# A change to a kernel

A Trainium2 kernel in raw Bass. Each change is traced through the code before it is run; then its result is given, and at the end why.

## The inputs

From the reference program:

~~~python
kernel_name = 'mk_gnn_ffn_d2_gnn_r32_3b1503'
~~~

The reference program's inputs, by name, type and shape:

~~~text
x: float32 [3125, 256]
src: int32 [53125]
dst: int32 [53125]
L0_gnn_W1: float32 [256, 256]
L0_gnn_a1_src: float32 [4, 64]
L0_gnn_a1_dst: float32 [4, 64]
L0_gnn_W2: float32 [256, 256]
L0_gnn_a2_src: float32 [1, 256]
L0_gnn_a2_dst: float32 [1, 256]
L0_ffn_gate_w: float32 [256, 16]
L0_ffn_gate_b: float32 [16]
L0_ffn_w1: float32 [16, 256, 512]
L0_ffn_b1: float32 [16, 512]
L0_ffn_w2: float32 [16, 512, 256]
L0_ffn_b2: float32 [16, 256]
L0_ffn_gamma: float32 [256]
L0_ffn_beta: float32 [256]
L1_gnn_W_qkv: float32 [256, 768]
L1_gnn_b_qkv: float32 [768]
L1_gnn_W_out: float32 [256, 256]
L1_gnn_b_out: float32 [256]
L1_ffn_Wr: float32 [256, 8]
L1_ffn_br: float32 [8]
L1_ffn_ln_g: float32 [8, 256]
L1_ffn_ln_b: float32 [8, 256]
L1_ffn_W1: float32 [8, 256, 1024]
L1_ffn_b1: float32 [8, 1024]
L1_ffn_W2: float32 [8, 1024, 256]
L1_ffn_b2: float32 [8, 256]
~~~

## The kernel

This version passes the check below. Parts that the changes do not touch are left out, as marked.

~~~python
from contextlib import ExitStack, contextmanager
import numpy as np
import concourse.bass as bass
from concourse import mybir
F32 = mybir.dt.float32
I32 = mybir.dt.int32
ALU = mybir.AluOpType
ACT = mybir.ActivationFunctionType
AX = mybir.AxisListType.X
N, D, E = 3125, 256, 53125
W = 125
NW = N // W
NV = NW + 1
NT = E // W
G = 10
NB = 46
NP = NB * G
# ... lines 18 to 33 left out
ATT = [dict(H=4, ROW=260), dict(H=1, ROW=257), dict(H=8, ROW=512)]
def build(nc, t):
    with ExitStack() as top:
        def sb(name, shape, dt=F32, stack=top):
            return stack.enter_context(nc.sbuf_tensor(name, shape, dt))
        sems = [[]]
        def sem(name):
            sems[-1].append(nc.alloc_semaphore(name=name))
            return sems[-1][-1]
        def gather_sem(name):
            return top.enter_context(nc.semaphore(name))
# ... lines 45 to 63 left out
        head_tab = [nc.dram_tensor(f"head_tab{l}", (NP, D + 2 * ATT[l]["H"]), F32).ap() for l in range(3)]
        xn_tab = [nc.dram_tensor(f"xn_tab{f}", (N, D), F32).ap() for f in range(2)]
        y_tab = [nc.dram_tensor(f"y_tab{f}", (2 * N + 128 * FFN[f]["NBLK"], D), F32).ap() for f in range(2)]
# ... lines 67 to 69 left out
        ones = sb("ones", [128, 128])
        iota_row = sb("iota_row", [128, 128])
        iota_col = sb("iota_col", [128, 1])
        iota_neg = sb("iota_neg", [128, 1])
        mcode = sb("mcode", [W, NP])
# ... lines 75 to 86 left out
        def mm(*args, **kw):
            return nc.tensor.matmul(*args, **kw)
# ... lines 89 to 97 left out
        with phase() as ph:
            def ps(name, shape):
                return ph.enter_context(nc.psum_tensor(name, shape, F32))
# ... lines 101 to 146 left out
            block = ph.enter_context(nc.Block())
# ... lines 148 to 160 left out
            def _(pool):
                g.memset(ones[:], 1.0).then_inc(s_const, 1)
                pool.wait_ge(s_const, 1)
                g.affine_select(out=ident[:], in_=ones[:], compare_op=ALU.is_equal, fill=0.0, base=0,
                                pattern=[[-1, 128]], channel_multiplier=1).then_inc(s_const, 1)
                g.iota(iota_row[:], pattern=[[1, 128]], base=0, channel_multiplier=0,
                       allow_small_or_imprecise_dtypes=True).then_inc(s_const, 1)
                g.iota(iota_col[:], pattern=[[1, 1]], base=0, channel_multiplier=1,
                       allow_small_or_imprecise_dtypes=True).then_inc(s_const, 1)
                g.iota(tnum[:], pattern=[[1, NT]], base=0, channel_multiplier=0,
                       allow_small_or_imprecise_dtypes=True).then_inc(s_const, 1)
                g.iota(bnum[:], pattern=[[PQ, PC]], base=0, channel_multiplier=1,
                       allow_small_or_imprecise_dtypes=True).then_inc(s_const, 1)
                pool.wait_ge(s_tb, 1)
                for c in range(PC):
                    g.indirect_dma_start(out=er_i[:, c, :], out_offset=None, in_=t["edges"],
                                         in_offset=bass.IndirectOffsetOnAxis(ap=tb_i[:, c:c + 1], axis=0)
# ... lines 178 to 180 left out
            def _(pe):
                pe.wait_ge(s_const, 6)
                pe.wait_ge(s_stair, 1)
                for k in range(2):
                    last = mm(p_b[:, k, 0:NT], ones[0:1, 0:PQ], stair[0:1, k, :], start=True, stop=True)
                last.then_inc(s_bc, 1)
                pe.wait_ge(s_rows, 1)
                for c in range(PC):
# ... lines 189 to 192 left out
                    last = mm(p_h[:, c * PQ:(c + 1) * PQ], hdst[:, c:c + 1].to_broadcast([PQ, 8]),
# ... lines 194 to 201 left out
            def _(dve):
# ... lines 203 to 211 left out
                vd(v.tensor_scalar(low[:], ends[:], MAGIC, None, ALU.subtract))
                vd(v.tensor_tensor(span[:], low[0:1, 1, :], low[0:1, 0, :], ALU.subtract))
                vd(v.tensor_tensor_scan(out=stair[0:1, 0, :], data0=span[:], data1=zrow[:], initial=0.0,
                                        op0=ALU.add, op1=ALU.add))
                vd(v.tensor_tensor(stair[0:1, 0, :], stair[0:1, 0, :], span[:], ALU.subtract))
# ... lines 217 to 230 left out
                vd(v.tensor_tensor(wb[:], wb[:], bfirst[:], ALU.subtract))
# ... lines 232 to 241 left out
                vd(v.tensor_tensor(dl[:], dst, w125[:].unsqueeze(2).to_broadcast([PQ, PC, W]), ALU.subtract))
# ... lines 243 to 260 left out
                v.tensor_copy(mcode[:], p_t[0][:, 0:NP])
# ... lines 262 to 276 left out
        def window_stats(src, w):
            v.bn_stats(stats[:, bass.ds(w, 1), :].rearrange("p a b -> p (a b)"),
                       src[:, bass.ds(w, 1), :].rearrange("p a b -> p (a b)"))
        def norm_moments(dve, s_var, s_std):
            v.drain()
            v.tensor_tensor(mean[:], stats[:, :, 1], stats[:, :, 4], ALU.add)
            v.tensor_tensor(lt[0][:], stats[:, :, 1], stats[:, :, 4], ALU.subtract)
# ... lines 284 to 292 left out
        def norm_apply(dve, src, dst):
            with dve.Fori(0, 2) as i:
                for k in range(NV // 2):
                    w = i * (NV // 2) + k
                    v.tensor_scalar(dst[:, bass.ds(w, 1), :].rearrange("p a b -> p (a b)"),
                                    src[:, bass.ds(w, 1), :].rearrange("p a b -> p (a b)"),
                                    mean[:, bass.ds(w, 1)], rstd[:, bass.ds(w, 1)],
                                    ALU.subtract, ALU.mult)
# ... lines 301 to 306 left out
        def project(name, src, cols, loads, wt, emit, norm=False, dve_first=None, pe_first=None,
                    rows=None, row_dram=None, frees=None, fetch=None, normed=None):
            nb = (cols + 511) // 512
            with phase() as ph:
# ... lines 311 to 313 left out
                p_tr = [ph.enter_context(nc.psum_tensor(f"{name}p_tr{k}", [128, 512], F32)) for k in range(2)]
                p_o = [ph.enter_context(nc.psum_tensor(f"{name}p_o{k}", [128, 512 * nb], F32)) for k in range(2)]
# ... lines 316 to 323 left out
                block = ph.enter_context(nc.Block())
                @block.sync
                def _(sp):
# ... lines 327 to 333 left out
                    if rows is not None:
                        for k in range(2):
                            sp.sem_inc(s_row[k], 16)
                        with sp.Fori(0, NV // 2) as i:
                            for k in range(2):
                                sp.wait_ge(s_emit, i * 2 + k + 3)
                                sp.dma_start(row_dram[bass.ds(i * (2 * W) + k * W, W), :],
                                             rows[k][:]).then_inc(s_row[k], 16)
# ... lines 342 to 345 left out
                def _(act):
# ... lines 347 to 349 left out
                    def features(j, k, r):
                        act.wait_ge(s_turn, j + 3)
                        act.wait_ge(s_prod, j + 1)
                        a.activation(tr[:, k, :, 0:W],
                                     p_tr[k % 2][:, 0:256].rearrange("p (c w) -> p c w", c=KC)[:, :, 0:W],
                                     ACT.Copy).then_inc(s_feat, 1)
                    over(act, 0, NV, KP, features)
                @block.vector
                def _(dve):
# ... lines 359 to 365 left out
                    def fill(j, k):
                        if k == 3 or not isinstance(j, int):
                            dve.wait_ge(s_turn, j - 1)
                        v.tensor_copy(win[:, k, :], src[:, bass.ds(j, 1), :].rearrange("p a b -> p (a b)")
                                      ).then_inc(s_slot, 1)
                    def take(j, k):
                        if rows is not None:
# ... lines 373 to 384 left out
                def _(pe):
# ... lines 386 to 398 left out
                    def product(j, k):
                        pe.wait_ge(s_feat, j + 3)
                        pe.wait_ge(s_emit, j + 1)
                        for b in range(nb):
                            c0, c1 = b * 512, min(cols, b * 512 + 512)
                            for c in range(KC):
                                last = mm(p_o[k % 2][0:W, c0:c1], tr[:, k, c, 0:W], wt[:, c, c0:c1],
# ... lines 406 to 408 left out
                        turn(j + 2, (k + 2) % KP)
                        product(j, k)
                    turn(0, 0)
                    turn(1, 1)
                    over(pe, 0, NV - 2, KP, step)
                    for j in (NV - 2, NV - 1):
                        product(j, j % KP)
        def edges(l, acc, scale):
            H, RW, dots = ATT[l]["H"], D + 2 * ATT[l]["H"], l == 2
            V0 = D if dots else 0
            GW = V0 + RW
            GH = G * H
            K = 3
            KZ = 1 if dots else 3
            HS = 2 if dots else 1
            NG = G // 2 if dots else 1
            NZ = 2 if dots else 5
            DONE = (3, 5, 6, 8, 8) if dots else (0, 2, 3, 6, 7)
            TURNS = (G, None) if dots else (4, 8)
            name = f"e{l}_"
            with phase() as ph:
                rowbuf = [sb(f"{name}rowbuf{k}", [128, G, GW], F32, ph) for k in range(K)]
                idx = [sb(f"{name}idx{k}", [128, G], I32, ph) for k in range(K)]
                codet = [sb(f"{name}codet{k}", [W, G * W], F32, ph) for k in range(K)]
                gates = [sb(f"{name}gates{k}", [GH, W + 1], F32, ph) for k in range(K)]
                hot = [sb(f"{name}hot{k}", [W, G, W + 1], F32, ph) for k in range(K)]
                zb = [sb(f"{name}zb{k}", [W + 1, G, RW], F32, ph) for k in range(KZ)]
                prod = sb(f"{name}prod", [W, 3, 2 * D], F32, ph) if dots else sb(f"{name}prod", [W, GH], F32, ph)
                sc = sb(f"{name}sc", [W, GH], F32, ph)
                df = sb(f"{name}df", [W, GH], F32, ph)
                fw = sb(f"{name}fw", [GH, W], F32, ph)
                mx = sb(f"{name}mx", [GH, W], F32, ph)
                p_q = [ph.enter_context(nc.psum_tensor(f"{name}p_q{k}", [W, 512], F32)) for k in range(NG)]
# ... lines 442 to 447 stand in the diff
                s_seen = sem(name + "seen")
                s_rows = [gather_sem(f"{name}rows{k}") for k in range(K)]
                s_far = sem(name + "far")
                s_codet = sem(name + "codet")
                s_miss = sem(name + "miss")
                s_hot = sem(name + "hot")
                s_q = sem(name + "q")
                s_mul = sem(name + "mul")
                s_red = sem(name + "red")
                s_sc = sem(name + "sc")
                s_tsc = sem(name + "tsc")
                s_fw = sem(name + "fw")
                s_mx = sem(name + "mx")
                s_tm = sem(name + "tm")
                s_df = sem(name + "df")
                s_w = sem(name + "w")
                s_wv = sem(name + "wv")
                s_z = sem(name + "z")
                s_zb = sem(name + "zb")
                s_acc = sem(name + "acc")
                s_hs = [sem(f"{name}hs{k}") for k in range(KZ * HS)]
                block = ph.enter_context(nc.Block())
                def windows_of(engine, n, count=1):
                    return nc.values_load_multi_w_load_instructions(
                        wtab[0:1, bass.ds(n * G, count * G)], engines=[engine], min_val=0, max_val=NW,
                        skip_runtime_bounds_check_because="the table was made with min(., NW) of values >= 0")[1]
                @block.sync
                def _(sp):
                    def load(n, k, r):
                        sp.wait_ge(s_q, n * NG + NG)
                        sp.dma_start(codet[k][:],
                                     code_tab[bass.ds(n * G, G), :].rearrange("(o g) e -> o (g e)", o=1)
                                     .to_broadcast([W, G * W])).then_inc(s_codes[k], 16)
                        sp.wait_ge(s_mx, n + 1)
                        sp.dma_start(idx[k][:], srcs_tab[bass.ds(n, 1)].rearrange("a p g -> (a p) g")
                                     ).then_inc(s_ld[k], 16)
                        sp.dma_start(gates[k][:],
                                     gate_tab[bass.ds(n * G, G), :].unsqueeze(1)
                                     .to_broadcast([G, H, W + 1])).then_inc(s_ld[k], 16)
                    over(sp, 0, NB, K, load)
                @block.gpsimd
                def _(pool):
                    def gather(n, k, r):
                        pool.wait_ge(s_ld[k], r * 32 + 32)
                        for q in range(G):
                            pool.wait_ge(s_z, n * G + (q + 1))
                            pool.sem_inc(s_go, 1)
                            g.indirect_dma_start(
                                out=rowbuf[k][:, q, 0:ATT[l]["ROW"]], out_offset=None, in_=row_tab[l],
                                in_offset=bass.IndirectOffsetOnAxis(ap=idx[k][:, q:q + 1], axis=0)
                            ).then_inc(s_rows[k], 16)
                    over(pool, 0, NB, K, gather)
                @block.scalar
                def _(act):
                    act.sem_inc(s_zb, NZ)
                    for k in range(KZ * HS):
                        act.sem_inc(s_hs[k], 16)
                    def code_t(n, k, r):
                        act.wait_ge(s_codes[k], r * 16 + 16)
                        a.activation(codet[k][:], codet[k][:], ACT.Abs, bias=iota_neg[0:W, :]).then_inc(s_far, 1)
                        act.wait_ge(s_far, n + 1)
                        a.activation(codet[k][:], codet[k][:], ACT.Relu, scale=-1.0, bias=ones[0:W, 0:1]
                                     ).then_inc(s_codet, 1)
                    def distance(n, k, q):
                        a.activation(hot[k][:, q, :], iota_row[0:W, 0:W + 1], ACT.Abs, scale=-1.0,
                                     bias=mcode[:, bass.ds(n * G + q, 1)]).then_inc(s_miss, 1)
                    def one_hots(n, k):
                        act.wait_ge(s_miss, n * G + G)
                        a.activation(hot[k][:], hot[k][:], ACT.Relu, scale=-1.0, bias=ones[0:W, 0:1]
# ... lines 517 to 525 stand in the diff
                        act.dma_start(head_tab[l][bass.ds(n * G + pairs * part, pairs), :]
                                      .rearrange("(o g) r -> o g r", o=1),
                                      zb[k % KZ][HEAD:HEAD + 1, pairs * part:pairs * (part + 1), :]
                                      ).then_inc(s_hs[part if dots else k], 16)
                    def batch(n, k, r, codes=True, hots=dots, ahead=True):
                        if codes and not dots:
                            code_t(n + 2, *slot(k, r, 2, K))
                        part = G // HS
                        for q in range(G):
                            if q % part == 0:
                                if dots:
                                    act.wait_ge(s_hs[q // part], n * 16 + 16)
                                else:
                                    act.wait_ge(s_hs[k], r * 16 + 16)
# ... lines 540 to 547 stand in the diff
                                distance(n + K, k, q)
                        if dots:
                            if ahead:
                                weigh(n + 1, (k + 1) % K)
                            if codes:
                                code_t(n + 3, *slot(k, r, 3, K))
                            if hots:
                                one_hots(n + K, k)
                        heads(n, k, HS - 1)
                    code_t(0, 0, 0)
                    code_t(1, 1, 0)
                    if dots:
                        for k in range(K):
                            for q in range(G):
                                distance(k, k, q)
                            one_hots(k, k)
                    weigh(0, 0)
                    if dots:
                        code_t(2, *slot(0, 0, 2, K))
                    coded = NB - (3 if dots else 2)
                    over(act, 0, coded, K, batch)
                    for n in range(coded, NB):
                        batch(n, n % K, n // K, codes=False, hots=dots and n + K < NB, ahead=n + 1 < NB)
                    for k in range(KZ * HS):
                        act.wait_ge(s_hs[k], 16 * (1 + len(range(k % KZ, NB, KZ))))
                @block.tensor
# ... lines 574 to 579 stand in the diff
                        if dots:
                            for q in range(NG):
                                if q == 1 and turn is not None:
                                    turn_maxima(turn)
                                pe.wait_ge(s_mul, n * NG + (q + 1))
                                for r in range(2):
                                    last = mm(p_q[q][:, r * D:(r + 1) * D],
                                              codet[k][:, (2 * q + r) * W:(2 * q + r + 1) * W],
                                              z[:, bass.ds(wins[2 * q + r], 1), :].rearrange("p a b -> p (a b)"),
                                              start=True, stop=True)
                                last.then_inc(s_q, 1)
                        else:
                            pe.wait_ge(s_sc, n + 1)
                            for q in range(G):
                                last = mm(p_q[0][:, q * H:(q + 1) * H], codet[k][:, q * W:(q + 1) * W],
                                          dwin[:, bass.ds(wins[q], 1), 0:H].rearrange("p a b -> p (a b)"),
                                          start=True, stop=True)
                            last.then_inc(s_q, 1)
                    def turn_scores(n):
                        pe.wait_ge(s_sc, n + 2)
                        pe.sem_inc(s_seen, 1)
                        nc.tensor.transpose(p_sc, sc[:], ident[0:W, 0:W]).then_inc(s_tsc, 1)
                    def turn_maxima(n):
                        pe.wait_ge(s_mx, n + (1 + K))
                        pe.sem_inc(s_seen, 1)
                        nc.tensor.transpose(p_m, mx[:], ident[0:GH, 0:GH]).then_inc(s_tm, 1)
                    def batch(n, k, r, ahead=True):
                        if ahead:
                            spread(n + 1, (k + 1) % K, turn=n if dots else None)
                        elif dots:
                            turn_maxima(n)
                        pe.wait_ge(s_hot, n * G + G)
                        for q in range(G + 1):
                            if ahead and q == TURNS[0]:
                                turn_scores(n + 1)
                            if ahead and q == TURNS[1]:
                                turn_maxima(n + 1)
                            if q in (0, G // 2):
# ... lines 618 to 623 stand in the diff
                    turn_scores(0)
                    if not dots:
                        turn_maxima(0)
                    over(pe, 0, NB - 1, K, batch)
                    batch(NB - 1, (NB - 1) % K, (NB - 1) // K, ahead=False)
                @block.vector
                def _(dve):
                    v.memset(acc[:], 0.0).then_inc(s_acc, KZ * G)
                    dve.sem_inc(s_mul, NG)
# ... lines 633 to 645 stand in the diff
                        if q >= 3:
                            dve.wait_ge(s_red, n * NG + (q - 2))
                        dve.wait_ge(s_q, n * NG + (q + 1 + K * NG))
                        v.tensor_tensor(prod[:, q % 3, :].rearrange("p (r d) -> p r d", r=2),
                                        rowbuf[k][0:W, 2 * q:2 * q + 2, 0:D],
                                        p_q[q][:].rearrange("p (r d) -> p r d", r=2),
                                        ALU.mult).then_inc(s_mul, 1)
                    def batch(n, k, r, wins=None, ahead=True):
                        def add_before(lo, hi):
                            if wins is not None:
                                for q in range(lo, hi):
                                    add_up(n - 1, (k - 1) % K, q, wins, ahead)
                        dve.wait_ge(s_rows[k], r * (16 * G) + 16 * G)
                        if dots:
                            multiply(n, k, 0)
                            for q in range(NG):
                                if q + 1 < NG:
                                    multiply(n, k, q + 1)
                                dve.wait_ge(s_mul, n * NG + (q + 1 + NG))
                                v.tensor_reduce(sc[:, 2 * H * q:2 * H * (q + 1)],
                                                prod[:, q % 3, :].rearrange("p (h d) -> p h d", d=D // H),
                                                AX, ALU.add).then_inc(s_red, 1)
                                if q > NG - 1 - DONE[0]:
                                    add_before(q - NG + DONE[0], q - NG + DONE[0] + 1)
                            dve.wait_ge(s_red, n * NG + NG)
                            dve.sem_inc(s_sc, 1)
                        else:
                            dve.wait_ge(s_q, n + (1 + K))
                            v.tensor_tensor(prod[:].rearrange("p (g h) -> p g h", h=H),
                                            rowbuf[k][0:W, :, D:D + H],
                                            p_q[0][:, 0:GH].rearrange("p (g h) -> p g h", h=H),
                                            ALU.add).then_inc(s_mul, 1)
                            dve.wait_ge(s_mul, n + 2)
                            v.scalar_tensor_tensor(out=sc[:], in0=prod[:], scalar=0.2, in1=prod[:],
                                                   op0=ALU.mult, op1=ALU.max).then_inc(s_sc, 1)
                        add_before(DONE[0], DONE[1])
                        dve.wait_ge(s_tsc, n + 1)
                        dve.wait_ge(s_ld[k], r * 32 + 32)
                        v.tensor_tensor_scan(out=fw[:], data0=gates[k][:, 0:W], data1=p_sc, initial=FAR,
                                             op0=ALU.add, op1=ALU.max).then_inc(s_fw, 1)
                        add_before(DONE[1], DONE[2])
                        dve.wait_ge(s_fw, n + 1)
                        v.tensor_tensor_scan(out=mx[:, ::-1], data0=gates[k][:, 1:W + 1][:, ::-1],
                                             data1=fw[:, ::-1], initial=FAR,
                                             op0=ALU.add, op1=ALU.max).then_inc(s_mx, 1)
                        add_before(DONE[2], DONE[3])
                        dve.wait_ge(s_tm, n + 1)
                        v.tensor_tensor(df[:], sc[:], p_m, ALU.subtract).then_inc(s_df, 1)
                        v.tensor_tensor(rowbuf[k][0:W, :, V0 + D + H:V0 + RW],
# ... lines 695 to 707 stand in the diff
                    batch(0, 0, 0)
                    turns = (NB - K) // K
                    with dve.Fori(0, turns) as i:
                        wins = windows_of(mybir.EngineType.DVE, i * K, K)
                        for k in range(K):
                            batch(i * K + (k + 1), *slot(0, i, k + 1, K), wins[k * G:(k + 1) * G])
                    for n in range(turns * K + 1, NB):
                        batch(n, n % K, n // K, windows_of(mybir.EngineType.DVE, n - 1), ahead=n - 1 + K < NB)
                    wins = windows_of(mybir.EngineType.DVE, NB - 1)
                    for q in range(G):
                        add_up(NB - 1, (NB - 1) % K, q, wins, False)
        def merge(l, acc, scale, finish):
            H, RW = ATT[l]["H"], D + 2 * ATT[l]["H"]
            name = f"m{l}_"
            with phase() as ph:
                hrows = sb(name + "hrows", [PQ, PC, RW], F32, ph)
                hm = sb(name + "hm", [8, NP], F32, ph)
                hf = sb(name + "hf", [8, NP], F32, ph)
                hr = sb(name + "hr", [PQ, PC, H], F32, ph)
                hx = sb(name + "hx", [PQ, PC, H], F32, ph)
                winof = sb(name + "winof", [PQ, NV], F32, ph)
                oh = sb(name + "oh", [PQ, 2, PC, W], F32, ph)
                acc2 = sb(name + "acc2", [W, NV, RW], F32, ph)
                sm = [sb(f"{name}sm{k}", [W, NW, H], F32, ph) for k in range(5)]
                part = [sb(f"{name}part{k}", [W, 5, D], F32, ph) for k in range(2)]
                p_r = ph.enter_context(nc.psum_tensor(name + "p_r", [8, 512], F32))
                p_c = ph.enter_context(nc.psum_tensor(name + "p_c", [PQ, 512], F32))
                p_w = [ph.enter_context(nc.psum_tensor(f"{name}p_w{k}", [W, 512], F32)) for k in range(2)]
                s_in, s_iota, s_r, s_hm, s_c, s_hx, s_hr, s_hv = [
                    sem(name + n) for n in ("in", "iota", "r", "hm", "c", "hx", "hr", "hv")]
                s_oh = sem(name + "oh")
                s_p = sem(name + "p")
                s_ev = sem(name + "ev")
                s_sh, s_ex = sem(name + "sh"), sem(name + "ex")
                block = ph.enter_context(nc.Block())
# ... lines 743 to 747 left out
                def _(pool):
                    g.iota(winof[:], pattern=[[W, NV]], base=0, channel_multiplier=0,
                           allow_small_or_imprecise_dtypes=True).then_inc(s_iota, 1)
                @block.tensor
                def _(pe):
                    pe.sem_inc(s_p, 2)
                    pe.wait_ge(s_in, 16)
                    for c in range(PC):
                        last = nc.tensor.transpose(p_r[0:H, c * PQ:(c + 1) * PQ], hrows[:, c, D + H:RW],
# ... lines 757 to 764 left out
                    with pe.Fori(0, NV // 2) as i:
                        for k in range(2):
                            pe.wait_ge(s_oh, i * 2 + k + 1)
                            pe.wait_ge(s_ev, i * 2 + k + 1)
                            for c in range(PC):
                                last = mm(p_w[k][:, 0:RW], oh[:, k, c, :], hrows[:, c, :],
# ... lines 771 to 773 left out
                def _(act):
                    act.sem_inc(s_ev, 2)
                    act.wait_ge(s_hx, 1)
                    a.activation(hr[:], hx[:], ACT.Exp, scale=scale).then_inc(s_hr, 1)
                    with act.Fori(0, NV // 2) as i:
                        for k in range(2):
                            act.wait_ge(s_p, i * 2 + k + 3)
                            a.activation(acc2[:, bass.ds(i * 2 + k, 1), :].rearrange("p a b -> p (a b)"),
                                         p_w[k][:, 0:RW], ACT.Copy).then_inc(s_ev, 1)
                    act.wait_ge(s_sh, 1)
                    a.activation(sm[0][:], sm[0][:], ACT.Exp, scale=scale)
                    a.activation(sm[1][:], sm[1][:], ACT.Exp, scale=scale).then_inc(s_ex, 1)
                @block.vector
                def _(dve):
# ... lines 788 to 797 left out
                    v.tensor_tensor(hx[:], hrows[:, :, D + H:RW], top_m, ALU.subtract).then_inc(s_hx, 1)
                    dve.wait_ge(s_hr, 1)
                    v.tensor_tensor(hrows[:, :, D + H:RW], top_m, hfirst[:].unsqueeze(2).to_broadcast([PQ, PC, H]),
# ... lines 801 to 803 left out
                    v.tensor_tensor(body, body, hr[:].unsqueeze(3).to_broadcast([PQ, PC, H, D // H]),
                                    ALU.mult).then_inc(s_hv, 1)
                    dve.wait_ge(s_iota, 1)
                    with dve.Fori(0, NV // 2) as i:
                        for k in range(2):
                            dve.wait_ge(s_p, i * 2 + k + 1)
                            for c in range(PC):
                                last = v.tensor_scalar(oh[:, k, c, :], iota_row[0:PQ, 0:W],
                                                       winof[:, bass.ds(i * 2 + k, 1)], hdst[:, c:c + 1],
# ... lines 813 to 816 left out
                    den1, max1 = acc1[:, :, D:D + H], acc1[:, :, D + H:RW]
                    den2, max2 = ac2[:, :, D:D + H], ac2[:, :, D + H:RW]
# ... lines 819 to 823 left out
                    v.tensor_tensor(sm[0][:], sm[0][:], sm[2][:], ALU.subtract)
                    v.tensor_tensor(sm[1][:], sm[1][:], sm[2][:], ALU.subtract)
# ... lines 826 to 837 left out
                    for c in range(0, NW, 5):
                        for k, ac in enumerate((acc1, ac2)):
                            v.tensor_tensor(part[k][:].rearrange("p w (h d) -> p w h d", h=H),
                                            ac[:, c:c + 5, 0:D].rearrange("p w (h d) -> p w h d", h=H),
                                            sm[k][:, c:c + 5, :].unsqueeze(3).to_broadcast([W, 5, H, D // H]),
# ... lines 843 to 849 left out
        def experts(f):
# ... lines 851 to 853 left out
            with ExitStack() as keep:
# ... lines 855 to 859 left out
                resident = keep.enter_context(ExitStack())
# ... lines 861 to 870 left out
                with phase() as ph:
                    gw = sb(name + "gw", [128, KC, NE], F32, ph)
                    gb = sb(name + "gb", [W, NE], F32, ph)
                    project(name + "g_", z, NE,
                            [(gw[:], t[f"gate_w{f}"].rearrange("(c p) e -> p c e", p=128)),
                             (gb[:], t[f"gate_b{f}"].to_broadcast([W, NE]))], gw,
                            lambda j, k, p: v.tensor_tensor(logit[:, bass.ds(j, 1), :].rearrange("p a b -> p (a b)"),
                                                            p[0:W, 0:NE], gb[:], ALU.add), norm=True,
                            fetch=fetch, normed=keep_rows if f == 0 else None)
                with phase() as ph:
# ... lines 881 to 900 left out
                    p_rank = ph.enter_context(nc.psum_tensor(name + "p_rank", [W, 512], F32))
                    p_col = ph.enter_context(nc.psum_tensor(name + "p_col", [W, 512], F32))
                    p_slot = ph.enter_context(nc.psum_tensor(name + "p_slot", [128, 512], F32))
                    s_const, s_both, s_ranks, s_dd, s_ee, s_var, s_std, s_again, s_hot, s_slot = [
                        sem(name + n) for n in ("const", "both", "ranks", "dd", "ee", "var", "std", "again",
                                                "hot", "slot")]
                    block = ph.enter_context(nc.Block())
                    @block.gpsimd
                    def _(pool):
                        g.iota(order[:], pattern=[[-1, NE]], base=NE, channel_multiplier=0,
                               allow_small_or_imprecise_dtypes=True).then_inc(s_const, 1)
                        g.iota(steps[:], pattern=[[128, NW]], base=0, channel_multiplier=0,
                               allow_small_or_imprecise_dtypes=True).then_inc(s_const, 1)
                        g.iota(bnum[:], pattern=[[1, NBLK]], base=0, channel_multiplier=0,
                               allow_small_or_imprecise_dtypes=True).then_inc(s_const, 1)
                        g.affine_select(out=lower[:], in_=ones[0:W, 0:W], compare_op=ALU.is_ge, fill=0.0, base=-1,
                                        pattern=[[1, W]], channel_multiplier=-1).then_inc(s_const, 1)
                        g.iota(ticket[:], pattern=[[N, 2], [W, NW]], base=1, channel_multiplier=1,
                               allow_small_or_imprecise_dtypes=True).then_inc(s_const, 1)
                        g.iota(spare[:], pattern=[[128, NBLK]], base=2 * N + 1, channel_multiplier=1,
# ... lines 921 to 928 left out
                    def _(pe):
                        pe.wait_ge(s_both, 1)
                        flat = both[:].rearrange("p w e -> p (w e)")
                        mm(p_rank[:, 0:NW * NE], lower[:], flat, start=True, stop=True)
                        mm(p_col[:, 0:NW * NE], ones[0:W, 0:W], flat, start=True, stop=True).then_inc(s_ranks, 1)
                        for q in range(2 * NW):
                            if q % 10 == 0:
                                pe.wait_ge(s_hot, q // 10 + 1)
                            last = mm(p_slot[:, 0:NBLK], lanes[:, q, :], blks[:, q, :],
# ... lines 938 to 940 left out
                    def _(act):
# ... lines 942 to 944 left out
                        a.activation(ee[:], dd[:], ACT.Exp).then_inc(s_ee, 1)
                    @block.vector
                    def _(dve):
                        def wide(ap):
                            return ap.unsqueeze(2).to_broadcast([W, NW, NE])
                        def each(ap):
                            return ap.unsqueeze(1).to_broadcast([W, NW, NE])
                        if f == 1:
                            norm_stats(dve, z, s_var, s_std)
                            for w in range(NW):
                                v.tensor_scalar(z[:, w, :], z[:, w, :], mean[:, w:w + 1], rstd[:, w:w + 1],
                                                ALU.subtract, ALU.mult).then_inc(s_again, 1)
                        dve.wait_ge(s_const, 6)
                        def pick(src, best, hot):
# ... lines 959 to 962 left out
                            vd(v.tensor_tensor(hot[:], key[:], wide(kmax[:]), ALU.is_equal))
# ... lines 964 to 968 left out
                        v.tensor_tensor(dd[:], top2[:], top1[:], ALU.subtract)
# ... lines 970 to 983 left out
                        vd(v.tensor_tensor(cmp3, run[:, :, NW - 1:NW].to_broadcast([W, NE, NW]),
                                           steps[:].unsqueeze(1).to_broadcast([W, NE, NW]), ALU.is_gt))
# ... lines 986 to 988 left out
                        vd(v.tensor_tensor(zer[:], cend[:], nblk[:], ALU.subtract))
                        vd(v.tensor_scalar(zer[:], zer[:], 128.0, None, ALU.mult))
                        v.tensor_tensor(run[:], run[:], colt[:], ALU.subtract)
# ... lines 992 to 1001 left out
                        vd(v.tensor_scalar(blk[:], blk[:], MAGIC, None, ALU.subtract))
# ... lines 1003 to 1005 left out
                        for c in range(0, 2 * NW, 10):
                            v.tensor_tensor(lanes[:, c:c + 10, :],
                                            iota_row[0:W, :].unsqueeze(1).to_broadcast([W, 10, 128]),
                                            lane[:, c:c + 10].unsqueeze(2).to_broadcast([W, 10, 128]), ALU.is_equal)
                            for q in range(c, c + 10):
                                v.tensor_scalar(blks[:, q, :], iota_row[0:W, 0:NBLK], blk[:, q:q + 1],
                                                tick[:, q:q + 1], ALU.is_equal, ALU.mult)
                            v.drain().then_inc(s_hot, 1)
                        vd(v.tensor_tensor(bcmp[:], cend[0:1, :].unsqueeze(1).to_broadcast([1, NBLK, NE]),
                                           bnum[:].unsqueeze(2).to_broadcast([1, NBLK, NE]), ALU.is_le))
# ... lines 1016 to 1030 left out
                with phase() as ph:
                    KS = 4
# ... lines 1033 to 1037 left out
                    p_x = [ph.enter_context(nc.psum_tensor(f"{name}p_x{k}", [128, 512], F32)) for k in range(2)]
                    p_h = [ph.enter_context(nc.psum_tensor(f"{name}p_h{k}", [128, max(4, FC), 128], F32)) for k in range(2)]
                    p_y = [ph.enter_context(nc.psum_tensor(f"{name}p_y{k}", [128, 512], F32)) for k in range(2)]
                    s_w = [sem(f"{name}w{k}") for k in range(KS)]
# ... lines 1042 to 1049 left out
                    block = ph.enter_context(nc.Block())
                    def expert_of(engine, b, count=1):
                        return nc.values_load_multi_w_load_instructions(
                            bexp[0:1, bass.ds(b, count)], engines=[engine], min_val=0, max_val=NE - 1,
                            skip_runtime_bounds_check_because="the table was made with min(., NE - 1)")[1]
                    @block.sync
                    def _(sp):
                        def load(b, k):
                            ex = sp.value_load(bexp[0:1, bass.ds(b, 1)], min_val=0, max_val=NE - 1)
                            sp.dma_start(pack[k][:], t[f"pack{f}"][bass.ds(ex, 1)].rearrange("a p c -> (a p) c")
                                         ).then_inc(s_w[k], 16)
# ... lines 1061 to 1066 left out
                        for k in range(KS):
                            sp.wait_ge(s_w[k], 16 * (NBLK // KS))
                    @block.gpsimd
                    def _(pool):
                        def take(b, k):
                            g.indirect_dma_start(out=xb[k][:], out_offset=None, in_=xn_tab[f],
                                                 in_offset=bass.IndirectOffsetOnAxis(ap=tok[:, b:b + 1], axis=0)
                                                 ).then_inc(s_xb[k], 16)
                        def give(b, k):
                            pool.wait_ge(s_ys, b + 3)
                            g.indirect_dma_start(out=y_tab[f], in_=yb[k][:], in_offset=None,
                                                 out_offset=bass.IndirectOffsetOnAxis(ap=home[:, b:b + 1], axis=0)
# ... lines 1079 to 1091 left out
                    def _(pe):
# ... lines 1093 to 1102 left out
                        def hidden(b, k, r):
                            pe.wait_ge(s_w[k], r * 16 + 16)
                            pe.wait_ge(s_hs, b * FC + FC)
                            pe.wait_ge(s_xs, b + 3)
                            for j in range(FC):
                                for c in range(KC):
                                    o = c * cf["F"] + j * 128
                                    last = mm(p_h[k % 2][:, j, :], pack[k][:, o:o + 128], xt[k % 2][:, c, :],
                                              start=c == 0, stop=c == KC - 1)
                                last.then_inc(s_h, 1)
                        def output(b, k, ex):
                            pe.wait_ge(s_ys, b + 1)
                            for j in range(FC):
                                pe.wait_ge(s_hs, b * FC + (j + 1 + 2 * FC))
                                last = mm(p_y[k % 2][:, 0:D], ht[k % 2][:, j, :],
                                          w2[:, bass.ds(ex, 1), j * D:(j + 1) * D].rearrange("p a m -> p (a m)"),
# ... lines 1119 to 1139 left out
                    def _(act):
                        act.sem_inc(s_hs, 2 * FC)
                        def activate(b, k, r):
                            act.wait_ge(s_w[k], r * 16 + 16)
# ... lines 1144 to 1152 left out
                    def _(dve):
                        dve.sem_inc(s_xs, 2)
                        dve.sem_inc(s_ys, 2)
                        def features(b, k, r):
# ... lines 1157 to 1160 left out
                            else:
                                dve.wait_ge(s_w[k], r * 16 + 16)
# ... lines 1163 to 1168 left out
                        def result(b, k, r, ex, stored=True):
# ... lines 1170 to 1172 left out
                            v.tensor_tensor(yb[k][:], p_y[k % 2][:, 0:D],
                                            b2[:, bass.ds(ex, 1), :].rearrange("p a m -> p (a m)"), ALU.add
# ... lines 1175 to 1194 left out
                with phase() as ph:
                    CH = 5
# ... lines 1197 to 1201 left out
                    block = ph.enter_context(nc.Block())
# ... lines 1203 to 1207 left out
                    def _(dve):
                        into = z if f == 0 else xcur
                        if f == 0:
                            dve.wait_ge(s_g, 32)
                        for w in range(NW):
# ... lines 1213 to 1218 left out
                            v.scalar_tensor_tensor(out=into[:, w, :], in0=got[0][:, w, :], scalar=wt2[0][:, w:w + 1],
                                                   in1=into[:, w, :], op0=ALU.mult, op1=ALU.add).then_inc(s_c, 1)
                            dve.wait_ge(s_c, w + 1)
                            v.scalar_tensor_tensor(out=into[:, w, :], in0=got[1][:, w, :], scalar=wt2[1][:, w:w + 1],
                                                   in1=into[:, w, :], op0=ALU.mult, op1=ALU.add).then_inc(s_used, 1)
                        if f == 0:
# ... lines 1225 to 1227 left out
                            def centre(w):
                                v.scalar_tensor_tensor(out=z[:, w, :], in0=z[:, w, :], scalar=mean[:, w:w + 1],
                                                       in1=gb2[:, 0, :], op0=ALU.subtract, op1=ALU.mult
# ... lines 1231 to 1239 left out
                    def _(sp):
# ... lines 1241 to 1243 left out
                        for c in range(0, NW, CH):
                            for k in range(2):
                                rows = y_tab[f][k * N + c * W:k * N + (c + CH) * W, :].rearrange(
                                    "(w p) d -> p w d", p=W)
                                split_rows(sp, lambda lo, hi: got[k][lo:hi, c:c + CH, :],
                                           lambda lo, hi: rows[lo:hi], s_got[c // CH])
# ... lines 1250 to 1260 left out
        with ExitStack() as gat:
            for l in range(2):
                H, RW = ATT[l]["H"], D + 2 * ATT[l]["H"]
                src = z if l == 0 else None
                with phase() as ph:
                    wnat = sb(f"wnat{l}", [128, KC, D], F32, ph)
                    wts = sb(f"wts{l}", [128, KC, RW], F32, ph)
                    amat = sb(f"amat{l}", [128, KC, 2 * H], F32, ph)
                    rows = [sb(f"grow{l}_{k}", [W, D + H], F32, ph) for k in range(2)]
                    p_a = ph.enter_context(nc.psum_tensor(f"p_a{l}", [128, 512], F32))
                    s_pa, s_am, s_ld2 = sem(f"s_pa{l}"), sem(f"s_am{l}"), sem(f"s_al{l}")
                    def dve_first(dve, s_load, s_wts, _):
                        dve.wait_ge(s_pa, 1)
                        v.tensor_copy(wts[:, :, D:RW], p_a[:, 0:KC * 2 * H].rearrange("p (c h) -> p c h", c=KC))
                        v.drain().then_inc(s_wts, 1)
                    def pe_first(pe, _):
                        for ci in range(KC):
                            for co in range(KC):
                                last = mm(p_a[:, ci * 2 * H:(ci + 1) * 2 * H], wnat[:, co, ci * 128:(ci + 1) * 128],
# ... lines 1280 to 1298 left out
                    def emit(j, k, p):
                        v.tensor_copy(rows[k][:], p[0:W, 0:D + H])
                        return v.tensor_copy(dwin[:, bass.ds(j, 1), 0:H].rearrange("p a b -> p (a b)"),
                                             p[0:W, D + H:RW])
                    project(f"p{l}_", z, RW,
                            [(wnat[:], t[f"W{l}"].rearrange("(c p) i -> p c i", p=128)),
                             (wts[:, :, 0:D], t[f"WT{l}"].rearrange("(c p) o -> p c o", p=128))], wts, emit,
                            norm=l == 0, dve_first=dve_first, pe_first=pe_first, rows=rows, row_dram=row_tab[l])
                with phase() as ph:
                    acc = sb(f"acc{l}", [W + 1, NV, RW], F32, ph)
# ... lines 1309 to 1319 left out
        with phase() as ph:
            wq = sb("wq", [128, KC, 3 * D], F32, ph)
            bq = sb("bq", [W, 3 * D], F32, ph)
            rows = [sb(f"kv{k}", [W, 2 * D], F32, ph) for k in range(2)]
            def emit(j, k, p):
                v.tensor_tensor(z[:, bass.ds(j, 1), :].rearrange("p a b -> p (a b)"), p[0:W, 0:D], bq[:, 0:D], ALU.add)
                return v.tensor_tensor(rows[k][:], p[0:W, D:3 * D], bq[:, D:3 * D], ALU.add)
            project("pq_", z, 3 * D,
                    [(wq[:], t["Wqkv"].rearrange("(c p) o -> p c o", p=128)),
                     (bq[:], t["bqkv"].to_broadcast([W, 3 * D]))], wq, emit,
                    norm=True, rows=rows, row_dram=row_tab[2])
        with phase() as ph:
            RW = D + 2 * ATT[2]["H"]
            acc = sb("acc2x", [W + 1, NV, RW], F32, ph)
            edges(2, acc, float(DH) ** -0.5)
            def finish(c, part):
                for w in range(c, c + 5):
                    v.tensor_scalar(z[:, w, :], xcur[:, w, :], mean[:, w:w + 1], rstd[:, w:w + 1],
                                    ALU.subtract, ALU.mult)
# ... lines 1339 to 1343 left out
        with phase() as ph:
            wo = sb("wo", [128, KC, D], F32, ph)
            bo = sb("bo", [W, D], F32, ph)
            def add_bias(dve, s_load, s_wts, _):
                dve.wait_ge(s_load, 32)
                v.tensor_tensor(xcur[:], xcur[:], bo[:].unsqueeze(1).to_broadcast([W, NV, D]), ALU.add)
                v.drain().then_inc(s_wts, 1)
            def emit(j, k, p):
                xw = xcur[:, bass.ds(j, 1), :].rearrange("p a b -> p (a b)")
# ... lines 1353 to 1399 left out
~~~

## The check

Each version is built for the chip and then run in the instruction-level simulator with its race detector on. The run must end, and the outputs must be finite and agree with the reference within bounds. A version can fail by a data race, a semaphore race, a deadlock, NaN or inf, wrong values, a read of memory that it has not written, or a refusal by the build. The simulator fills memory that was never written with NaN and refuses most reads of bytes that still belong to an earlier tile.

## Change 1, to the kernel above

~~~diff
--- before.py
+++ after.py
@@ -442,6 +442,9 @@
                 p_z = [ph.enter_context(nc.psum_tensor(f"{name}p_z{k}", [W + 1, 512], F32)) for k in range(NZ)]
                 p_turn = ph.enter_context(nc.psum_tensor(f"{name}p_turn", [128, 512], F32))
                 p_sc, p_m = p_turn[0:GH, 0:W], p_turn[0:W, W:W + GH]
+                p_ex = p_turn[0:W, W + GH:W + 2 * GH].rearrange("p (g h) -> p g h", h=H)
+                p_iota = None if dots else ph.enter_context(nc.psum_tensor(name + "p_iota", [128, 512], F32))
+                s_iota = sem(name + "iota")
                 s_ld = [sem(f"{name}ld{k}") for k in range(K)]
                 s_codes = [sem(f"{name}codes{k}") for k in range(K)]
                 s_go = sem(name + "go")
@@ -517,9 +520,10 @@
                                      ).then_inc(s_hot, G)
                     def weigh(n, k):
                         act.wait_ge(s_df, n + 1)
-                        a.activation(rowbuf[k][0:W, :, V0 + D:V0 + D + H],
-                                     df[:].rearrange("p (g h) -> p g h", h=H),
-                                     ACT.Exp, scale=scale).then_inc(s_w, 1)
+                        act.wait_ge(s_wv, n * 2)
+                        for into in (rowbuf[k][0:W, :, V0 + D:V0 + D + H], p_ex):
+                            a.activation(into, df[:].rearrange("p (g h) -> p g h", h=H),
+                                         ACT.Exp, scale=scale).then_inc(s_w, 1)
                     def heads(n, k, part):
                         pairs = G // HS
                         act.wait_ge(s_zb, n * G + (pairs * (part + 1) + NZ))
@@ -540,8 +544,12 @@
                             if ahead and not dots and q == DONE[3]:
                                 weigh(n + 1, (k + 1) % K)
                             act.wait_ge(s_z, n * G + (q + 1 + K * G))
-                            act.wait_ge(s_acc, n * G + (q + 1))
-                            a.activation(zb[k % KZ][:, q, :], p_z[q % NZ][:, 0:RW], ACT.Copy).then_inc(s_zb, 1)
+                            if dots:
+                                act.wait_ge(s_acc, n * G + (q + 1))
+                                a.activation(zb[k % KZ][:, q, :], p_z[q % NZ][:, 0:RW], ACT.Copy).then_inc(s_zb, 1)
+                            else:
+                                a.activation(zb[k][96:W + 1, q, :], p_z[q % NZ][96:W + 1, 0:RW], ACT.Copy
+                                             ).then_inc(s_zb, 1)
                             if dots and q == part:
                                 heads(n, k, 0)
                             if hots:
@@ -574,6 +582,8 @@
                 def _(pe):
                     pe.sem_inc(s_z, K * G)
                     pe.sem_inc(s_q, K * NG)
+                    if not dots:
+                        mm(p_iota[:, 0:128], ones[0:1, :], iota_row[0:1, :], start=True, stop=True).then_inc(s_iota, 1)
                     def spread(n, k, turn=None):
                         wins = windows_of(mybir.EngineType.PE, n)
                         pe.wait_ge(s_codet, n + 1)
@@ -618,6 +628,8 @@
                                 pe.wait_ge(s_wv, n * 2 + (1 + q * 2 // G))
                             if q < G:
                                 pe.wait_ge(s_zb, n * G + (q + 1))
+                                if not dots:
+                                    pe.wait_ge(s_acc, n * G + (q + 1 + KZ * G - NZ))
                                 mm(p_z[q % NZ][:, 0:RW], hot[k][:, q, :], rowbuf[k][0:W, q, V0:V0 + RW],
                                    start=True, stop=True).then_inc(s_z, 1)
                     spread(0, 0)
@@ -633,13 +645,16 @@
                     dve.sem_inc(s_sc, 1)
                     dve.sem_inc(s_mx, K)
                     def one_hot(n, k, q):
-                        v.tensor_scalar(hot[k][:, q, :], iota_row[0:W, 0:W + 1], mcode[:, bass.ds(n * G + q, 1)],
+                        v.tensor_scalar(hot[k][:, q, :], p_iota[0:W, 0:W + 1], mcode[:, bass.ds(n * G + q, 1)],
                                         None, ALU.is_equal).then_inc(s_hot, 1)
                     def add_up(n, k, q, wins, ahead):
                         into = acc[:, bass.ds(wins[q], 1), :].rearrange("p a b -> p (a b)")
-                        dve.wait_ge(s_zb, n * G + (q + 1 + NZ))
+                        if dots:
+                            dve.wait_ge(s_zb, n * G + (q + 1 + NZ))
+                        else:
+                            dve.wait_ge(s_z, n * G + (q + 1 + K * G))
                         dve.wait_ge(s_acc, n * G + (q + KZ * G))
-                        v.tensor_tensor(into, into, zb[k % KZ][:, q, :], ALU.add).then_inc(s_acc, 1)
+                        v.tensor_tensor(into, into, zb[k % KZ][:, q, :] if dots else p_z[q % NZ][:, 0:RW], ALU.add).then_inc(s_acc, 1)
                         if ahead and not dots:
                             one_hot(n + K, k, q)
                     def multiply(n, k, q):
@@ -695,13 +710,14 @@
                                         p_m.rearrange("p (g h) -> p g h", h=H),
                                         first[:, bass.ds(n * G, G)].unsqueeze(2).to_broadcast([W, G, H]), ALU.mult)
                         add_before(DONE[3], DONE[4])
-                        dve.wait_ge(s_w, n + 1)
+                        dve.wait_ge(s_w, n * 2 + 2)
                         for half in (slice(0, G // 2), slice(G // 2, G)):
                             rows = rowbuf[k][0:W, half, V0:V0 + D].rearrange("p g (h d) -> p g h d", h=H)
-                            v.tensor_tensor(rows, rows, rowbuf[k][0:W, half, V0 + D:V0 + D + H].unsqueeze(3)
+                            v.tensor_tensor(rows, rows, p_ex[:, half, :].unsqueeze(3)
                                             .to_broadcast([W, G // 2, H, D // H]), ALU.mult).then_inc(s_wv, 1)
                         add_before(DONE[4], G)
                     if not dots:
+                        dve.wait_ge(s_iota, 1)
                         for k in range(K):
                             for q in range(G):
                                 one_hot(k, k, q)
~~~

### Trace

1. The hunks in order.
 - Hunk 1: `p_ex` becomes a view of `p_turn`. `p_iota` is one new bank unless `dots`. `s_iota` is new.
 - Hunk 2: `weigh` waits on `s_wv` and runs two Exp activations, into `rowbuf` and into `p_ex`, so `s_w` gains 2 a batch.
 - Hunk 3: without dots, ACT copies only partitions 96 to W of `p_z` to `zb` and drops its `s_acc` wait.
 - Hunk 4: PE fills `p_iota` with one matmul.
 - Hunk 5: PE gains an `s_acc` wait before writing `p_z`.
 - Hunk 6: `one_hot` reads `p_iota`. `add_up` reads `p_z` after an `s_z` wait.
 - Hunk 7: the DVE waits for `s_w` at `n * 2 + 2`, multiplies by `p_ex`, and waits on `s_iota` at the start.

2. PSUM space. Without dots: NG 1 + NZ 5 + `p_turn` 1 + `p_iota` 1 = 8 banks. With dots: 5 + 2 + 1 = 8, and `p_iota` is None. Both equal the eight banks exactly. `p_ex` columns are 165 to 205 for H=4, 135 to 145 for H=1 and 205 to 285 for H=8, all inside 512 and disjoint from `p_m` (125 to 165, 125 to 135, 125 to 205).

3. Operand rules. The multiply has `rows` in SBUF and `p_ex` in PSUM, and `add_up` has `into` in SBUF and `p_z` in PSUM: one PSUM tensor each, within the Trainium skill's limit on its PSUM page. `one_hot` has one PSUM tensor and an SBUF pointer scalar. ACT writes fp32 to PSUM. The slice `96:W+1` is 30 partitions starting at a quadrant boundary.

4. `p_iota`. The matmul has K=1: `ones[0:1, :]` against `iota_row[0:1, :]` gives column numbers 0 to 127 in every row, each a single product by one. `one_hot` reads columns 0 to 125. The first `one_hot` calls follow `dve.wait_ge(s_iota, 1)`, so the read comes after the write. The bank is not written again in the phase.

5. Reuse of `p_z`, with i = n*10 + q. Could PE overwrite a bank that the DVE still needs? `s_acc` starts at 30, so add i-5 brings it to i+26. PE waits for `n * G + (q + 1 + KZ * G - NZ)` = i + 26. ACT's side: `s_zb` starts at 5, copy i-5 brings it to i+1, and PE waits for i+1. First trip: q=0 needs 26 and has 30; q=5 needs 31, meaning add(0,0). Middle, n=20, q=3: needs 229, and add 198 gives 229. Last, i=459: needs 485, and add 454 gives 485. Both readers are awaited.

6. `add_up` waits for `s_z` at i + 31. PE pre-increments by 30 and matmul i brings it to i+31, so the data is there. The following `one_hot(n + K, k, q)` overwrites `hot[k][:, q, :]`, whose reader was that same matmul.

7. ACT's removed `s_acc` wait protected `zb` from being overwritten while the DVE read it. The DVE no longer reads `zb` here. The remaining reader is the `heads` DMA, and `act.wait_ge(s_hs[k], r * 16 + 16)` still stands before the first copy into slot k. That DMA reads only partition `HEAD`, whose value is in an omitted line; the `W + 1` rows suggest W = 125, inside 96 to 125, but this is unseen.

8. Does the new PE wait close a cycle? PE batch n does z(n,0) to z(n,4) needing add(n-1,5) to add(n-1,9).
 - DVE batch n does adds 3 to 5 after mx, add 6 before the `s_w` wait, and adds 7 to 9 after the multiplies. PE starts z(n,0) after the first multiply, so adds 5 and 6 are behind it, and 7 to 9 need only `s_z` of batch n-1.
 - At q=4, `turn_scores(n + 1)` needs sc(n+1), which needs the spread already issued and the adds just listed.
 - z(n,5) to z(n,7) need add(n,0) to add(n,2). Adds 0 and 1 precede the `s_tsc` wait, and add 2 follows fw, whose transpose was issued at q=4.
 - At q=8, `turn_maxima(n + 1)` needs mx(n+1), which follows add(n,2). z(n,8) and z(n,9) need add(n,3) and add(n,4), which come before the `s_tm` wait.
 - ACT reaches `weigh(n + 1)` after copies 0 to 5, all issued by then. Its `s_wv` wait of 2n+2 is met by batch n.
 - In the last batch, z(45,5) needs add(45,0), run by the final loop with no other wait. No cycle appears.

9. `s_w` and `s_wv`. Two Exp calls a batch make `s_w` 2n+2 after `weigh(n)`, the DVE's target. `s_wv` reaches 2n after batch n-1, so ACT rewrites `p_ex` only after both multiplies read it. For n=0 the wait is for 0. The matmul reads the `rowbuf` weights behind `s_wv`, and the multiplies signal that only after the `s_w` wait covering both activations.

10. PE writes to `p_turn` against `p_ex`. `turn_scores(m)` needs `s_sc` at m+2, meaning sc(m). In the DVE's strict FIFO, that increment follows the multiplies of m-1, themselves behind ACT's activations. `turn_maxima(m)` comes later still, and the ACT write of m follows df(m), which follows `turn_maxima(m)`. In layer 2, the DVE's `s_red` wait before `sem_inc(s_sc, 1)` gives the same order. So PE never writes that bank beside either engine.

11. Can ACT and the DVE meet in one bank?
 - After df signals `s_df`, the DVE still reads `p_m` for the `first` product, with no increment on it, while ACT may write `p_ex` in the same bank and quadrants. The bytes are disjoint, and ACT's `rowbuf` activation comes first, but no wait orders the pair.
 - In `p_z`, ACT's copy of partitions 96 to 125 and the DVE's add both follow `s_z` only: two readers of one bank and quadrant.
 - The Trainium skill's PSUM page reports both as collisions on silicon. Whether the check raises them depends on its granularity: at byte level, one pair is disjoint and the other is read against read.

12. Something about that granularity is printed. In `hidden`, PE writes column blocks j of one `p_h` tensor with `last.then_inc(s_h, 1)` per block and no wait between blocks, while `s_hs` counts per block on ACT's side. At least four 128-column blocks fit one bank. That points to ACT reading block j while PE writes block j+1 of the same bank in the version that passes. The body of `activate` is omitted, so this is an indication only.

13. Values. `p_ex` holds the same Exp as `rowbuf`. The DVE adds the same `p_z` numbers that formerly went through an exact Copy. Row 125 still reaches `zb` for the heads, given `HEAD` = W.

14. Weighing. Semaphore counts, reuse of banks, progress and values all hold. The riskiest new access is ACT's write of `p_ex` beside the DVE's read of `p_m`, with the double read of `p_z` next. No line orders either; only byte disjointness and read against read keep them from being a race. If the check works at bank level, the failure would be a data race. The forecast is a pass, with that as the main doubt.

Verdict before the run: it passes the check (chance of passing: 59 in 100).

### Result

The version failed with a data race.

~~~text
PsumBankConflict: PSUM bank conflict (core 0): Activation WRITE(e0_p_turn) and the earlier DVE READ(e0_p_turn) both use PSUM bank 6, partitions 0-31, and nothing orders them: the earlier instruction is DVE instruction #251 and engine Activation is only synchronized with DVE instructions through #250.
Prior Instruction I-2620 : DVE TensorTensor out=[dt.float32@e0_rowbuf0_set+260:[[2640, 125], [264, 10], [1, 4]]] in=[dt.float32@e0_p_turn_set+125:[[512, 125], [1, 40]], dt.float32@first_set:[[460, 125], [1, 10], [0, 4]]] op=AluOpType.mult 
Current Instruction I-1529 : ACT Activation out=[dt.float32@e0_p_turn_set+165:[[512, 125], [1, 40]]] in=[dt.float32@e0_df_set:[[40, 125], [1, 40]], 0, 1, 0] func=ActivationFunctionType.Exp  update:S[e0_w]++1
Prior Instruction Traceback:
  File
~~~

## Trying a fix

Step 11 found this: Activation I-1529 writes `p_ex` while DVE I-2620 (#251) reads `p_m` in bank 6; `s_df` covers only #250. The increment belongs on that product. Step 11's `p_z` read pair needs order too: `add_up` must follow ACT's copy through `s_zb`.

~~~diff
--- before.py
+++ after.py
@@ -650,8 +650,5 @@
                     def add_up(n, k, q, wins, ahead):
                         into = acc[:, bass.ds(wins[q], 1), :].rearrange("p a b -> p (a b)")
-                        if dots:
-                            dve.wait_ge(s_zb, n * G + (q + 1 + NZ))
-                        else:
-                            dve.wait_ge(s_z, n * G + (q + 1 + K * G))
+                        dve.wait_ge(s_zb, n * G + (q + 1 + NZ))
                         dve.wait_ge(s_acc, n * G + (q + KZ * G))
                         v.tensor_tensor(into, into, zb[k % KZ][:, q, :] if dots else p_z[q % NZ][:, 0:RW], ALU.add).then_inc(s_acc, 1)
@@ -706,8 +703,9 @@
                         add_before(DONE[2], DONE[3])
                         dve.wait_ge(s_tm, n + 1)
-                        v.tensor_tensor(df[:], sc[:], p_m, ALU.subtract).then_inc(s_df, 1)
+                        v.tensor_tensor(df[:], sc[:], p_m, ALU.subtract)
                         v.tensor_tensor(rowbuf[k][0:W, :, V0 + D + H:V0 + RW],
                                         p_m.rearrange("p (g h) -> p g h", h=H),
-                                        first[:, bass.ds(n * G, G)].unsqueeze(2).to_broadcast([W, G, H]), ALU.mult)
+                                        first[:, bass.ds(n * G, G)].unsqueeze(2).to_broadcast([W, G, H]), ALU.mult
+                                        ).then_inc(s_df, 1)
                         add_before(DONE[3], DONE[4])
                         dve.wait_ge(s_w, n * 2 + 2)
~~~

`s_df` now rises after both `p_m` reads, in every layer, and its count stays one a batch. Each add follows ACT's copy, which follows the matmul, so `hot` stays protected. The new risk is a cycle: copy 6 follows `weigh`, but add 6 follows the `s_df` increment, and copies 0 to 5 precede `weigh`. None closes. Another bank pair hidden so far remains the doubt. Chance of passing: 85 in 100.

The patched version passed the check.

The run confirms that the repaired order passes the check; the patched version was not run on a chip. The patch cures the named fault by moving an increment, with no added wait. It gives up two overlaps: ACT's Exp beside the `first` product, and ACT's `p_z` copy beside the DVE's add. The direct add from `p_z` and the read of `p_ex` remain. The `s_zb` hunk was not tested alone, so its need is not proven by a run.

## Why change 1 failed

The deciding rule is bank and quadrant, not address. It stands in the Trainium skill's PSUM page. Before the change ACT wrote no PSUM in `weigh`, and the DVE added from `zb`, so neither pair existed.

The result on a chip could be wrong: colliding reads mostly return wrong data, though a write that collides only with a read landed intact. Whether they overlap here is not measured; ACT's `rowbuf` activation comes first.

The trace in hindsight. The error was in steps 12 and 14, which let byte disjointness outweigh the pair that step 11 had found. Step 12 inferred finer granularity from the `p_h` blocks in `hidden`, although the body of `activate` was not available to show an unordered read. One bank holds exactly four such blocks, not at least four, and PE writes `FC` blocks, a number that is not printed. The message refutes the finer granularity: its two accesses cover 40 columns each, from 125 and from 165, and share no byte. Against it stood the report, cited in step 11, that both pairs collide on silicon.

Step 11's second pair, the reads of `p_z`, was also unordered. In the patched version `s_zb` starts at 5 without dots, copy i raises it to i+6, and `add_up` waits for i+6. Whether the check would have reported that pair was not run.

To carry over. When a change gives an engine a new access to a PSUM bank that another engine already uses, check that waits order it, before or after, against each access of that engine to the same bank and quadrant. Of its own engine's compute, an increment on a compute instruction vouches only for the instruction that carries it and for those before it. Disjoint columns do not close the question.
